# Column-halved last shared-expert unit, with its final store split across two DMA queues

A Trainium2 kernel in raw Bass, reviewed for correctness before it was run.

## The reference

~~~python
import numpy as np
import jax
import jax.numpy as jnp
def _softmax(x, axis=-1):
    return jax.nn.softmax(x, axis=axis)
def _gelu(x):
    return jax.nn.gelu(x, approximate=True)
def _silu(x):
    return jax.nn.silu(x)
def _sigmoid(x):
    return jax.nn.sigmoid(x)
def _layernorm(x, axis=-1, eps=1e-05):
    m = jnp.mean(x, axis=axis, keepdims=True)
    v = jnp.var(x, axis=axis, keepdims=True)
    return (x - m) / jnp.sqrt(v + eps)
def _scatter_add(tgt, idx, src, axis=0):
    return tgt.at[idx].add(src)
def _segment_sum(src, seg, n):
    return jax.ops.segment_sum(src, seg, n)
kernel_name = 'mk_adaln_ffn_d1_seqx_r4_062ded'
def setup_inputs(seed: int=0):
    np.random.seed(seed)
    _w = jnp.asarray
    def _rec_inputs():
        import jax
        import jax.numpy as jnp
        _rk = jax.random.key(seed)
        x = -0.0002071 + 1 * jax.random.normal(jax.random.fold_in(_rk, 1), (64, 64, 256), jnp.float32)
        _lenS = 64 - jax.random.randint(jax.random.fold_in(_rk, 7), (64,), 0, max(1, 64 // 4) + 1, jnp.int32)
        _lenS2 = 64 - jax.random.randint(jax.random.fold_in(_rk, 8), (64,), 0, max(1, 64 // 4) + 1, jnp.int32)
        cond_8 = jax.random.uniform(jax.random.fold_in(_rk, 11), (64, 8), jnp.float32, 0.0, 0.983423)
        return (x, cond_8)
    x, cond_8 = _rec_inputs()
    def _L0_cond_setup():
        import jax, jax.numpy as jnp
        import numpy as np
        R = 16
        ALPHA = 32.0
        SCALING = ALPHA / R
        key = jax.random.key(seed)
        ks = jax.random.split(key, 6)
        B, T, C, O, E = (16, 375, 256, 256, 8)
        x = jax.random.normal(ks[0], (B, T, C), dtype=jnp.float32)
        w = jax.random.uniform(ks[1], (B, E), dtype=jnp.float32)
        W_base = jax.random.normal(ks[2], (O, C), dtype=jnp.float32) * 0.02
        b_base = jax.random.normal(ks[3], (O,), dtype=jnp.float32) * 0.02
        As = jax.random.normal(ks[4], (E, R, C), dtype=jnp.float32) * 0.02
        Bs = jax.random.normal(ks[5], (E, O, R), dtype=jnp.float32) * 0.02
        return {'x': x, 'w': w, 'W_base': W_base, 'b_base': b_base, 'As': As, 'Bs': Bs}
    _L0_cond_all = _L0_cond_setup()
    _L0_cond_in = {k: v for k, v in _L0_cond_all.items() if k in ('W_base', 'b_base', 'As', 'Bs')}
    del _L0_cond_all
    def _L0_ffn_setup():
        import jax, jax.numpy as jnp
        import numpy as np
        B, S, D = (1, 512, 256)
        E, K, F = (8, 2, 352)
        NS = 2
        SCALE = 2.5
        def _swiglu_mlp(x, wg, wu, wd):
            return jax.nn.silu(x @ wg) * (x @ wu) @ wd
        key = jax.random.key(seed)
        ks = jax.random.split(key, 8)
        s = 0.02
        return {'hidden_states': jax.random.normal(ks[0], (B, S, D), jnp.float32), 'gate_w': jax.random.normal(ks[1], (E, D), jnp.float32) * s, 'w_gate': jax.random.normal(ks[2], (E, D, F), jnp.float32) * s, 'w_up': jax.random.normal(ks[3], (E, D, F), jnp.float32) * s, 'w_down': jax.random.normal(ks[4], (E, F, D), jnp.float32) * s, 'sw_gate': jax.random.normal(ks[5], (D, F * NS), jnp.float32) * s, 'sw_up': jax.random.normal(ks[6], (D, F * NS), jnp.float32) * s, 'sw_down': jax.random.normal(ks[7], (F * NS, D), jnp.float32) * s}
    _L0_ffn_all = _L0_ffn_setup()
    _L0_ffn_in = {k: v for k, v in _L0_ffn_all.items() if k in ('gate_w', 'w_gate', 'w_up', 'w_down', 'sw_gate', 'sw_up', 'sw_down')}
    del _L0_ffn_all
    return {'x': x, 'cond_8': cond_8, 'L0_cond_W_base': _L0_cond_in['W_base'], 'L0_cond_b_base': _L0_cond_in['b_base'], 'L0_cond_As': _L0_cond_in['As'], 'L0_cond_Bs': _L0_cond_in['Bs'], 'L0_ffn_gate_w': _L0_ffn_in['gate_w'], 'L0_ffn_w_gate': _L0_ffn_in['w_gate'], 'L0_ffn_w_up': _L0_ffn_in['w_up'], 'L0_ffn_w_down': _L0_ffn_in['w_down'], 'L0_ffn_sw_gate': _L0_ffn_in['sw_gate'], 'L0_ffn_sw_up': _L0_ffn_in['sw_up'], 'L0_ffn_sw_down': _L0_ffn_in['sw_down']}
def reference(x, cond_8, L0_cond_W_base, L0_cond_b_base, L0_cond_As, L0_cond_Bs, L0_ffn_gate_w, L0_ffn_w_gate, L0_ffn_w_up, L0_ffn_w_down, L0_ffn_sw_gate, L0_ffn_sw_up, L0_ffn_sw_down):
    import jax
    import jax.numpy as jnp
    def _L0_cond_ref(x, w, W_base, b_base, As, Bs):
        import jax, jax.numpy as jnp
        import numpy as np
        R = 16
        ALPHA = 32.0
        SCALING = ALPHA / R
        out = jnp.einsum('btc,oc->bto', x, W_base) + b_base
        h = jnp.einsum('btc,erc->bter', x, As)
        lora = jnp.einsum('bter,eor,be->bto', h, Bs, w)
        return out + lora * SCALING
    def _L0_ffn_ref(hidden_states, gate_w, w_gate, w_up, w_down, sw_gate, sw_up, sw_down):
        import jax, jax.numpy as jnp
        import numpy as np
        B, S, D = (1, 512, 256)
        E, K, F = (8, 2, 352)
        NS = 2
        SCALE = 2.5
        def _swiglu_mlp(x, wg, wu, wd):
            return jax.nn.silu(x @ wg) * (x @ wu) @ wd
        identity = hidden_states
        x = hidden_states.reshape(-1, hidden_states.shape[-1])
        T = x.shape[0]
        logits = x.astype(jnp.float32) @ gate_w.astype(jnp.float32).T
        scores = jax.nn.softmax(logits, axis=-1)
        topk_w, topk_i = jax.lax.top_k(scores, K)
        topk_w = topk_w / (topk_w.sum(-1, keepdims=True) + 1e-20) * SCALE
        combine = jnp.zeros((T, E), jnp.float32).at[jnp.arange(T)[:, None], topk_i].set(topk_w)
        g = jax.nn.silu(jnp.einsum('td,edf->etf', x, w_gate)) * jnp.einsum('td,edf->etf', x, w_up)
        expert_out = jnp.einsum('etf,efd->etd', g, w_down)
        y = jnp.einsum('te,etd->td', combine, expert_out).astype(x.dtype)
        y = y.reshape(identity.shape)
        return y + _swiglu_mlp(identity, sw_gate, sw_up, sw_down)
    x = x + _L0_ffn_ref(_L0_cond_ref(x, cond_8, L0_cond_W_base, L0_cond_b_base, L0_cond_As, L0_cond_Bs), L0_ffn_gate_w, L0_ffn_w_gate, L0_ffn_w_up, L0_ffn_w_down, L0_ffn_sw_gate, L0_ffn_sw_up, L0_ffn_sw_down)
    return x
_drawn_inputs = setup_inputs
def setup_inputs(seed=0):
    import zlib
    import numpy as np
    out = dict(_drawn_inputs(seed))
    spreads = {}
    factors = {}
    for name, (base, spread) in spreads.items():
        noise = np.random.default_rng([zlib.crc32(name.encode()), seed]).standard_normal(out[name].shape)
        drawn = base * np.exp(spread * noise) if base else spread * noise
        out[name] = jnp.asarray(drawn.astype(out[name].dtype))
    for name, factor in factors.items():
        out[name] = (out[name] * factor).astype(out[name].dtype)
    return out
~~~

## The kernel before

This version passed the check below.

Parts that the change does not touch are left out, as marked.

~~~python
from contextlib import ExitStack
import concourse.bass as bass
from concourse import mybir
F32 = mybir.dt.float32
F32R = mybir.dt.float32r
BF16 = mybir.dt.bfloat16
F16 = mybir.dt.float16
U16 = mybir.dt.uint16
I32 = mybir.dt.int32
ALU = mybir.AluOpType
ACT = mybir.ActivationFunctionType
AX = mybir.AxisListType
P = 128
TOPK = 2
LORA_SCALING = 2.0
ROUTED_SCALE = 2.5
def adaln_moe(nc, x, cond, w_base, b_base, lora_a, lora_b, gate_w, w_gate, w_up, w_down,
              sw_gate, sw_up, sw_down, out):
    NB, SEQ, D = x.shape
    E, RANK, _ = lora_a.shape
    F = w_gate.shape[2]
    FS = sw_gate.shape[1]
    T = NB * SEQ
    NT = T // P
    K = D // P
    ER = E * RANK
    DX = D + E
    FULL = F // P
    REST = F - FULL * P
    FC = FULL + 1
    NBLK = (TOPK * T + E * (P - 1)) // P
    NBLKP = NBLK + NBLK % 2
    GT = 512
    TG = GT // P
    HT = TG // 2
    NG = T // GT
    GB = GT // SEQ
    SFULL = FS // P
    HALF = FS - SFULL * P
    NC = SFULL + 1
    SW = 2 * FS
    NPG = 5
    NPRE = NPG * NC
    UE = NPRE
    UP = NPRE + NBLK
    TURN = 12
    WARM = 12
    RANK_AT, HOT_AT = 4, 9
    SOON = NT // 2
    N_HOT = 9
    def hot_tiles(u):
        first = [0]
        for w in range(HOT_AT, u + 1):
            first.append(min(first[-1] + (1, 3, 3, 3, 3, 1)[w % NC], NT))
        return range(first[-2], first[-1]) if u >= HOT_AT else range(0)
    LIST_AT = next(u for u in range(HOT_AT, NPRE) if NT - 1 in hot_tiles(u)) + 1
# ... lines 57 to 59 left out
    x1_dram = nc.dram_tensor("x1_halves", (T, 2 * D), U16, kind="Internal").ap()
    base_dram = nc.dram_tensor("base_rows", (NPG * GT, D), F32, kind="Internal").ap()
    y_dram = nc.dram_tensor("y_rows", (TOPK * T + NBLKP * P, D), F32, kind="Internal").ap()
    with ExitStack() as ctx:
        def sb(name, shape, dt=F32, where=ctx):
            return where.enter_context(nc.sbuf_tensor(name, shape, dt))
        def sem(name):
            return ctx.enter_context(nc.semaphore(name))
        bank = [ctx.enter_context(nc.psum_tensor(f"bank{i}", [P, 512], F32)) for i in range(8)]
# ... lines 69 to 116 left out
        GU, DN = K * 2 * F, FC * D
        REC = GU + DN
        HI, LO = 0, E * REC
        PAD = NT // 2
# ... lines 121 to 184 left out
        s_pool = sem("s_pool")
        s_raw, s_word, s_xsh, s_xsl = sem("s_raw"), sem("s_word"), sem("s_xsh"), sem("s_xsl")
        s_G, s_U, s_act, s_g, s_gh, s_gl = (sem(f"s_{n}") for n in ("G", "U", "act", "mul", "gh", "gl"))
        s_D, s_first, s_fin = sem("s_D"), sem("s_first"), sem("s_fin")
        s_res, s_base = sem("s_res"), sem("s_base")
        s_r, s_exp, s_exp_in = sem("s_r"), sem("s_exp"), sem("s_exp_in")
        s_mark, s_sums, s_rank = sem("s_mark"), sem("s_sums"), sem("s_rank")
        s_ids, s_hot, s_perm, s_routed, s_blk = sem("s_ids"), sem("s_hot"), sem("s_perm"), sem("s_routed"), sem("s_blk")
        s_row = [sem(f"s_row{i}") for i in range(3)]
        s_turn = [sem(f"s_turn{i}") for i in range(2)]
        s_rlo, s_rhi, s_rth, s_rtl, s_gT_e = sem("s_rlo"), sem("s_rhi"), sem("s_rth"), sem("s_rtl"), sem("s_gT_e")
        s_y = sem("s_y")
        s_sc = [sem(f"s_sc{i}") for i in range(4)]
        s_acc = [sem(f"s_acc{j}") for j in range(NG)]
        s_mix, s_emix, s_out = sem("s_mix"), sem("s_emix"), sem("s_out")
        block = ctx.enter_context(nc.Block())
        TX, MAIN, HB = bank[0:2], [bank[2], bank[3], bank[4], bank[6]], bank[5]
        G_B, U_B, Y_B = [bank[0], bank[2]], [bank[1], bank[3]], bank[4:6]
        RANK_B, PERM_B = bank[6], bank[7]
        IOTA_AT = (NT + 1) * E
        NB_AT = IOTA_AT + P + NBLKP
        assert NB_AT + E <= 512
        EG, EU, TB, YE = bank[0], bank[1], bank[2], bank[6:8]
        RT_B, TIE_AT = bank[7], NT * E
        RED_AT = TIE_AT + SOON * E
        MAX_AT = RED_AT + SOON
        assert MAX_AT + TG <= 512
        def known(i, below):
            return isinstance(i, int) and i < below
        def unit(j, c):
            return j * NC + c if j < NPG else UP + (j - NPG) * NC + c
        def n_up(u):
            if u < NPRE:
                return u + 1 - (u + 1) // NC
            if u < UP:
                return u + 1 - NPG
            return u + 1 - NPG - (u + 1 - UP) // NC
        def xs_of(j):
            return (j + NPG) % 2 if j < NPG else (1 if (j - NPG) % 2 == 0 else 2)
        def xs_before(j):
            return j - 1 if j == NPG else (j - 2 if j >= 2 and j != NPG + 1 else None)
        def three_pass(pe, o, lh, ll, rh, rl, start, stop, skip=False):
            pe.matmul(o, lh, rh, start=start, stop=False, skip_group_check=skip)
            pe.matmul(o, lh, rl, start=False, stop=False, skip_group_check=skip)
# ... lines 229 to 234 left out
        N_SPART = 6
# ... lines 236 to 239 left out
        N_PART = 4
        TURN_OF = [0, 1, 2, 3, 4, 5, 7, 6]
        @block.sync
        def _(sp):
# ... lines 244 to 254 left out
            def load_shared_dn():
                sp.dma_start(sd_own[:, 0:SFULL, :], sw_down[0:SFULL * P, :].rearrange("(c p) d -> p c d", p=P)
                             ).then_inc(s_sraw[K], 16)
                for h in range(2):
                    sp.dma_start(sd_own[h * HALF:(h + 1) * HALF, SFULL, :], sw_down[SFULL * P:FS, :]).then_inc(s_sraw[K], 16)
            def load_expert(e):
                for w, c in ((w_gate, 0), (w_up, F)):
# ... lines 262 to 267 left out
            def store_x1(i):
                sp.wait_ge(s_half, 2 * (i + 1))
                sp.dma_start(x1_dram[i * GT:(i + 1) * GT, :].rearrange("(t p) d -> p t d", p=P), x1_half[i % 2][:]
                             ).then_inc(s_x1st[i % 2], 16)
            def load_raw(j, to):
                sp.wait_ge(s_x1st[j % 2], 16 * (j // 2 + 1))
                if 1 <= j <= NPG or j >= NPG + 2:
                    sp.wait_ge(s_xsh, 2 * j)
                sp.dma_start_transpose(to[:], x1_dram[j * GT:(j + 1) * GT, :]).then_inc(s_raw, 16)
            def turn_rows(i):
                sp.wait_ge(s_row[i % 3], 16 * (i // 3 + 1))
# ... lines 279 to 311 left out
            def store_base(j):
                sp.wait_ge(s_fin, 2 * (j + 1))
                sp.dma_start(base_dram[j * GT:(j + 1) * GT, :].rearrange("(t p) d -> p t d", p=P), y_sb[:]).then_inc(s_base, 16)
            load_expert(2)
# ... lines 316 to 338 left out
            def load_sums(j):
                start = base_dram if j < NPG else x_rows
                sp.dma_start(acc[j][:], start[j * GT:(j + 1) * GT, :].rearrange("(t p) d -> p t d", p=P)).then_inc(s_acc[j], 16)
                for c in range(TOPK):
                    r = c * T + j * GT
                    sp.dma_start(pick[c][j][:], y_dram[r:r + GT, :].rearrange("(t p) d -> p t d", p=P)).then_inc(s_acc[j], 16)
            def store_own(j):
                for h in range(2):
                    sp.wait_ge(s_fin, 2 * j + h + 1)
                    r = j * GT + h * 2 * P
                    sp.dma_start(out_rows[r:r + 2 * P, :].rearrange("(t p) d -> p t d", p=P), acc[j][:, 2 * h:2 * h + 2, :]
                                 ).then_inc(s_out, 16)
            def store_early(j):
                sp.wait_ge(s_emix, TOPK * TG * (j + 1))
                sp.dma_start(out_rows[j * GT:(j + 1) * GT, :].rearrange("(t p) d -> p t d", p=P), acc[j][:]).then_inc(s_out, 16)
            sp.wait_ge(s_D, UP)
            sp.wait_ge(s_base, 16 * NPG)
            load_raw(NPG + 1, raw_p)
            for i in range(4):
                sp.wait_ge(s_sc[i], 16 * ((NBLK - i + 3) // 4))
            load_sums(NPG)
            load_sums(0)
            load_sums(NPG + 1)
            load_sums(1)
            load_raw(NPG + 2, raw_p)
            load_sums(2)
            load_sums(NPG + 2)
            store_own(NPG)
            load_sums(3)
            store_early(0)
            load_sums(4)
            store_early(1)
            store_early(2)
            store_own(NPG + 1)
            store_early(3)
            store_early(4)
            last = NG - 1
            for n, (first, end) in enumerate(((0, 2), (2, 3), (3, 4))):
                sp.wait_ge(s_fin, 2 * last + n + 1)
                r = last * GT
                sp.dma_start(out_rows[r + first * P:r + end * P, :].rearrange("(t p) d -> p t d", p=P),
                             acc[last][:, first:end, :]).then_inc(s_out, 16)
            sp.wait_ge(s_out, 16 * (2 * (NG - NPG) + 1 + NPG))
        @block.gpsimd
        def _(pool):
            n_pool = [0]
            def link(ins):
                n_pool[0] += 1
                ins.then_inc(s_pool, 1)
                pool.wait_ge(s_pool, n_pool[0])
            pool.memset(spare[:], 0.0)
            link(pool.memset(ident[:], 1.0))
            pool.affine_select(out=ident[:], in_=ident[:], compare_op=ALU.is_equal, fill=0.0, base=0,
                               pattern=[[-1, P]], channel_multiplier=1).then_inc(s_ident, 1)
            small = dict(allow_small_or_imprecise_dtypes=True)
            pool.iota(down_e[:], pattern=[[-1, E]], base=E, channel_multiplier=0, **small)
# ... lines 395 to 409 left out
            def shared_low(i):
                own_ap, hi, lo = shared_part(i)
                pool.wait_ge(s_shi, i + 1)
                pool.tensor_tensor(lo, own_ap, hi.bitcast(F32), ALU.subtract).then_inc(s_slo, 1)
            def routed_low(e):
                for i in range(N_PART):
                    own_ap, hi, lo = routed_part(e, i)
                    pool.wait_ge(s_whi, TURN_OF[e] * N_PART + i + 1)
                    pool.tensor_tensor(lo, own_ap, hi.bitcast(F32), ALU.subtract).then_inc(s_wlo, 1)
            def split_low(j):
                b = xs_of(j)
                for k in range(K):
                    pool.wait_ge(s_xsh, 2 * j + k + 1)
                    pool.tensor_tensor(xs_l[b][:, k, :], xs_w[b][:, k, :], xs_h[b][:, k, :].bitcast(F32),
                                       ALU.subtract).then_inc(s_xsl, 1)
            def split_low_part(j, k, part):
                b, cols = xs_of(j), slice(part * P, (part + 1) * P)
# ... lines 427 to 483 left out
        def _(pe):
# ... lines 485 to 553 left out
            for o in range(K):
                mm = pe.matmul(bank[4][:, D:DX], b_raw[:, o, :], gate_t[:, o * E:(o + 1) * E], start=(o == 0), stop=(o == K - 1))
            mm.then_inc(s_fold, 1)
            for o in range(K):
                mm = pe.matmul(bank[6][:, 4 * E:5 * E], gate_t[:, K * E + o:K * E + o + 1].broadcast_to([P, P]),
                               gate_t[:, o * E:(o + 1) * E], start=(o == 0), stop=(o == K - 1))
            mm.then_inc(s_fold, 1)
            for i in range(NG):
                if i >= 1:
# ... lines 563 to 577 left out
                lora_out(i, 3)
            def into(to, j, col, ready):
                b, w = xs_of(j), slice(col * P, (col + 1) * P)
                for k in range(K):
                    mm = three_pass(pe, to[:, 0:GT], sg_h[:, k, w], sg_l[:, k, w], xs_h[b][:, k, :], xs_l[b][:, k, :],
                                    k == 0, k == K - 1)
                mm.then_inc(ready, 1)
            def gate(j, c):
                u = unit(j, c)
# ... lines 587 to 592 left out
                elif u < NPRE or u > UP + 1:
                    if c == 1:
                        pe.wait_ge(s_gl, u - 1)
                    else:
                        pe.wait_ge(s_act, u - 1)
                into(G_B[c % 2], j, c if c < SFULL else 2 * SFULL, s_G)
            def up(j, c):
                u = unit(j, c)
                if c < SFULL:
                    if 2 <= u < NPRE or u > UP + 1:
                        pe.wait_ge(s_gl, u - 1)
                    into(U_B[c % 2], j, SFULL + c, s_U)
            def down(j, c):
                u, p = unit(j, c), c % 2
                pe.wait_ge(s_gl, u + 1)
                if c == 0 and j >= 1:
                    pe.wait_ge(s_fin, 2 * j)
                for t in range(TG):
                    to = Y_B[t // 2][:, (t % 2) * D:(t % 2 + 1) * D]
# ... lines 612 to 615 left out
                    else:
                        pe.matmul(to, gt_h[p][:, cols], sd_h[:, c, :], start=False, stop=False, skip_group_check=True)
                        mm = pe.matmul(to, gt_h[p][:, cols], sd_l[:, c, :], start=False, stop=True, skip_group_check=True)
                        if t == 1:
                            mm.then_inc(s_first, 1)
                mm.then_inc(s_D, 1)
            def rank():
                pe.wait_ge(s_const, 1)
                pe.wait_ge(s_sums, 1)
                W = (NT + 1) * E
                sums = upto_tile[(NT.bit_length() - 2) % 2]
                pe.matmul(RANK_B[:, 0:W], tri[:], mark[:, PAD:, :].rearrange("p t e -> p (t e)"),
                          start=True, stop=False)
                pe.matmul(RANK_B[:, 0:W], ones[:], sums[:, PAD - 1:, :].rearrange("p t e -> p (t e)"),
                          start=False, stop=True).then_inc(s_rank, 1)
            def permute(t):
                pe.wait_ge(s_hot, t + 1)
                for c in range(TOPK):
                    mm = pe.matmul(PERM_B[:, c * NBLKP:(c + 1) * NBLKP], row_hot[t % N_HOT][:, c, :], blk_hot[t % N_HOT][:, c, :],
                                   start=(t == 0 and c == 0), stop=(t == NT - 1), skip_group_check=True)
                mm.then_inc(s_perm, 1)
            order = [(j, c) for j in range(NG) for c in range(NC)]
            for u, (j, c) in enumerate(order[:NPRE]):
                gate(j, c)
                if u == RANK_AT + 1:
                    rank()
                if u >= 2:
                    down(*order[u - 2])
                for t in hot_tiles(u - 2):
                    permute(t)
                up(j, c)
            down(*order[NPRE - 2])
            pe.wait_ge(s_wlo, N_PART * E)
            pe.wait_ge(s_blk, 1)
            def expert_of(b):
                _, es = nc.values_load_multi_w_load_instructions(
                    blk_e[0:1, bass.ds(b, 1)], engines=[mybir.EngineType.PE], min_val=0, max_val=E - 1,
                    skip_runtime_bounds_check_because="VectorE clips them to E - 1", bass_reorder=False)
                return es[0]
            def e_turn_g(i):
                pe.wait_ge(s_g, i + (UE + 1))
                for c in range(FC):
                    n = P if c < FULL else REST
                    mm = pe.transpose(TB[0:n, c * P:(c + 1) * P], g[:, c * P:c * P + n], ident[:])
                mm.then_inc(s_gT_e, 1)
            def e_gate_up(i, par, e, following):
                pe.wait_ge(s_rtl, i + 1)
                e_next = e
                for to, c, ready in ((EG, 0, s_G), (EU, F, s_U)):
                    for k in range(K):
                        wh, wl = (w_all[:, h, bass.ds(e, 1), k * 2 * F + c:k * 2 * F + c + F]
                                  .rearrange("p e f -> p (e f)") for h in range(2))
                        mm = three_pass(pe, to[:, 0:F], rt_h[par][:, k * P:(k + 1) * P], rt_l[par][:, k * P:(k + 1) * P],
                                        wh, wl, k == 0, k == K - 1)
                    mm.then_inc(ready, 1)
                    if c == 0 and following is not None:
                        e_next = expert_of(following)
                return e_next
            def e_down(i, par, e):
                pe.wait_ge(s_gl, i + (UE + 1))
                if not known(i, 2):
                    pe.wait_ge(s_y, i - 1)
                for c in range(FC):
# ... lines 679 to 684 left out
                    mm = pe.matmul(YE[par][:, 0:D], gt_l[par][0:n, cols], high, start=False, stop=(c == FC - 1),
                                   skip_group_check=True)
                mm.then_inc(s_D, 1)
            def e_step(i, par, e_prev, e, following):
                e_turn_g(i - 1)
# ... lines 690 to 702 left out
            n_turns = (NBLK - 3) // TURN
            with pe.Fori(0, n_turns) as q:
                before, expert = as_kept()
                for s in range(TURN):
                    before, expert = expert, e_step(q * TURN + (2 + s), s % 2, before, expert, q * TURN + (3 + s))
                keep(before, expert)
            i = n_turns * TURN + 2
            before, expert = as_kept()
            for n in range(i, NBLK):
                before, expert = expert, e_step(n, n % 2, before, expert, None if n + 1 == NBLK else n + 1)
            e_turn_g(NBLK - 1)
            for v, (j, c) in enumerate(order[NPRE:]):
                gate(j, c)
                if v >= 2:
                    down(*order[NPRE + v - 2])
                if v == 0:
                    e_down(NBLK - 1, (NBLK - 1) % 2, before)
                up(j, c)
            for last in order[-2:]:
                down(*last)
        @block.scalar
        def _(sc):
            sc.dma_start(a_raw[:], lora_a.rearrange("e r c -> (e r) c")).then_inc(s_da, 16)
            sc.dma_start(cond_in[:], cond).then_inc(s_dcond, 16)
            sc.dma_start(g_raw[:], gate_w).then_inc(s_dg, 16)
            sc.dma_start(b_row[:], b_base.rearrange("(k p) -> k p", p=P)).then_inc(s_dc, 16)
            sc.wait_ge(s_ident, 1)
            sc.activation(spare[0:1, 2:3], ident[0:1, 0:1], ACT.Exp)
            sc.wait_ge(s_aT, 1)
            sc.copy(at_h[:].rearrange("p k r -> p (k r)"), bank[7][:, 0:K * P]).then_inc(s_ath, 1)
            def x_high(i):
                for k in range(K):
                    sc.wait_ge(s_tx, 2 * i + k + 1)
                    sc.copy(xt_h[i % 2][:, k, :], TX[k][:, 0:GT]).then_inc(s_txh, 1)
            def hw_high(i):
                sc.wait_ge(s_hw, i + 1)
                if i >= 1:
                    sc.wait_ge(s_p, TG * i)
                sc.copy(hw_h[:], HB[:, 0:GT]).then_inc(s_hwh, 1)
            def shared_high(i):
                sc.wait_ge(s_sraw[i // 2], 16 * (4, 4, 3)[i // 2])
                own_ap, hi, _ = shared_part(i)
                sc.copy(hi, own_ap).then_inc(s_shi, 1)
            def routed_high(e, i):
                if i == 0:
                    sc.wait_ge(s_wraw[e], 16 * 4)
                own_ap, hi, _ = routed_part(e, i)
                sc.copy(hi, own_ap).then_inc(s_whi, 1)
            def halves(i, h):
                sc.wait_ge(s_x1, TG * (i + 1))
                if i >= 2:
                    sc.wait_ge(s_x1st[i % 2], 16 * (i // 2))
                words = x1[i % 2][:].bitcast(U16).rearrange("p t (d h) -> p t d h", h=2)
                sc.copy(x1_half[i % 2][:, :, h * D:(h + 1) * D], words[:, :, 0:D, h]).then_inc(s_half, 1)
            def word(j, k, h):
                b, before = xs_of(j), xs_before(j)
                sc.wait_ge(s_raw, 16 * (j + 1))
                if before is not None:
                    sc.wait_ge(s_G, unit(before, NC - 1) + 1)
                words = xs_w[b][:, k, :].bitcast(U16).rearrange("p (t h) -> p t h", h=2)
                sc.copy(words[:, :, h], (raw if j <= NPG else raw_p)[:, 2 * h + k, :]).then_inc(s_word, 1)
            def split_high(j, k):
                b = xs_of(j)
                sc.wait_ge(s_word, 4 * j + 2 * k + 2)
                sc.copy(xs_h[b][:, k, :], xs_w[b][:, k, :]).then_inc(s_xsh, 1)
            def split(j, k):
                word(j, k, 0)
# ... lines 770 to 772 left out
            sc.wait_ge(s_gT, 1)
            sc.copy(gate_t[:], bank[6][:, 0:K * (E + 1)]).then_inc(s_gate, 1)
            sc.wait_ge(s_cT, 1)
            sc.copy(w_er[:], bank[7][:, K * P:K * P + NB]).then_inc(s_wer, 1)
            for k in range(K):
                sc.wait_ge(s_fold, k + 1)
                sc.copy(wa_h[:, k, :], bank[2 + k][:, 0:DX]).then_inc(s_wah, 1)
            def second_factor():
                sc.wait_ge(s_fold, K + 1)
                sc.copy(b_h[:], bank[4][:, 0:DX]).then_inc(s_bh, 1)
                sc.wait_ge(s_fold, K + 2)
                sc.copy(bias[:, D:DX], bank[6][:, 4 * E:5 * E]).then_inc(s_bg, 1)
            def router_exp(i):
                sc.wait_ge(s_exp_in, i + 1)
# ... lines 787 to 806 left out
                    split(0, i - 5)
            router_exp(NG - 1)
            sc.activation(spare[0:1, 2:3], ident[0:1, 0:1], ACT.Silu)
            def silu(j, c):
                u = unit(j, c)
                sc.wait_ge(s_G, u + 1)
                if u >= 1:
                    sc.wait_ge(s_g, u)
                if c < SFULL:
                    sc.activation(act[:], G_B[c % 2][:, 0:GT], ACT.Silu).then_inc(s_act, 1)
                else:
                    sc.activation(act[HALF:P, :], G_B[c % 2][0:HALF, 0:GT], ACT.Silu).then_inc(s_act, 1)
            def g_high(j, c):
                u, n = unit(j, c), P if c < SFULL else HALF
                sc.wait_ge(s_g, u + 1)
                if u >= 2:
                    sc.wait_ge(s_D, u if u == UP else u - 1)
                sc.copy(gt_h[c % 2][0:n, :], (U_B if c < SFULL else G_B)[c % 2][0:n, 0:GT]).then_inc(s_gh, 1)
            def r_word_high(i):
                sc.wait_ge(s_turn[i % 2], 16 * (i // 2 + 1))
                if i >= 2:
                    sc.wait_ge(s_U, n_up(UE + i - 2))
                words = rt_w[i % 2][:].bitcast(U16).rearrange("p (k s h) -> p k s h", k=K, h=2)
                sc.copy(words[:, :, :, 1], turned[i % 2][:, K:2 * K, :]).then_inc(s_rhi, 1)
            def r_high(i):
                sc.wait_ge(s_rlo, i + 1)
                sc.wait_ge(s_rhi, i + 1)
                sc.copy(rt_h[i % 2][:], rt_w[i % 2][:]).then_inc(s_rth, 1)
            def e_high(i):
                sc.wait_ge(s_gT_e, i + 1)
                sc.copy(gt_h[i % 2][:, 0:FC * P], TB[:, 0:FC * P]).then_inc(s_gh, 1)
            def e_silu(i):
                sc.wait_ge(s_G, UE + i + 1)
                sc.wait_ge(s_g, UE + i)
                sc.activation(act[:, 0:F], EG[:, 0:F], ACT.Silu).then_inc(s_act, 1)
            silu(0, 0)
            halves(NG - 1, 0)
# ... lines 844 to 861 left out
                    r_high(0)
            r_word_high(1)
            e_silu(0)
            r_high(1)
            for i in range(1, NBLK):
                if i + 1 < NBLK:
                    r_word_high(i + 1)
                e_high(i - 1)
                if i + 1 < NBLK:
                    r_high(i + 1)
                if 8 <= i < 14:
                    k, n = divmod(i - 8, 3)
                    if n < 2:
                        word(NPG, k, n)
                    else:
                        split_high(NPG, k)
                e_silu(i)
            e_high(NBLK - 1)
            for u in range(UP, UP + (NG - NPG) * NC):
                j, c = NPG + (u - UP) // NC, (u - UP) % NC
                silu(j, c)
                g_high(j, c)
                if c in (1, 2) and j + 1 < NG:
                    split(j + 1, c - 1)
        @block.vector
        def _(v):
            v.wait_ge(s_dcond, 16)
            v.tensor_scalar(cond_er[:].rearrange("b (e r) -> b e r", e=E),
                            cond_in[:].rearrange("b (e r) -> b e r", r=1).broadcast_to([NB, E, RANK]),
                            LORA_SCALING, None, ALU.mult).then_inc(s_cond, 1)
            v.wait_ge(s_ath, 1)
            v.tensor_tensor(at_l[:].rearrange("p k r -> p (k r)"), bank[7][:, 0:K * P],
                            at_h[:].rearrange("p k r -> p (k r)").bitcast(F32), ALU.subtract).then_inc(s_atl, 1)
            def x_low(i, k):
                v.wait_ge(s_txh, 2 * i + k + 1)
                v.tensor_tensor(xt_l[i % 2][:, k, :], TX[k][:, 0:GT], xt_h[i % 2][:, k, :].bitcast(F32),
                                ALU.subtract).then_inc(s_txl, 1)
            def lora_weigh(i):
                v.wait_ge(s_H, i + 1)
                if i == 0:
                    v.wait_ge(s_wer, 1)
                w = w_er[:, i * GB:(i + 1) * GB].rearrange("p (b o) -> p b o", o=1).broadcast_to([P, GB, SEQ])
                v.tensor_tensor(HB[:, 0:GT].rearrange("p (b o) -> p b o", b=GB),
                                HB[:, 0:GT].rearrange("p (b o) -> p b o", b=GB), w, ALU.mult).then_inc(s_hw, 1)
            def hw_low(i):
                v.wait_ge(s_hwh, i + 1)
                v.tensor_tensor(hw_l[:], HB[:, 0:GT], hw_h[:].bitcast(F32), ALU.subtract).then_inc(s_hwl, 1)
            def add_bias(i, t):
                v.wait_ge(s_p, TG * i + t + 1)
# ... lines 911 to 919 left out
            for k in range(K):
                v.wait_ge(s_wah, k + 1)
                v.tensor_tensor(wa_l[:, k, :], bank[2 + k][:, 0:DX], wa_h[:, k, :].bitcast(F32),
                                ALU.subtract).then_inc(s_wal, 1)
            count = [0]
            def link(ins, cost=2):
# ... lines 926 to 931 left out
            def logits_less_max(i):
# ... lines 933 to 936 left out
                v.tensor_tensor(pos[:, rows_of, :], of, most.rearrange("p (t o) -> p t o", o=1)
                                .broadcast_to([P, TG, E]), ALU.subtract).then_inc(s_exp_in, 1)
            chance = RT_B[:, 0:NT * E].rearrange("p (t e) -> p t e", e=E)
            def routing(first, end):
                n = end - first
                def part(a):
# ... lines 943 to 947 left out
                v.wait_ge(s_const, 1)
                v.wait_ge(s_exp, end // TG)
                total, p = RT_B[:, RED_AT:RED_AT + n], part(chance)
                tie = RT_B[:, TIE_AT:TIE_AT + n * E].rearrange("p (t e) -> p t e", e=E)
# ... lines 952 to 1070 left out
            def mul(j, c):
                u = unit(j, c)
                v.wait_ge(s_act, u + 1)
                if c < SFULL:
                    v.wait_ge(s_U, n_up(u))
                    v.tensor_tensor(U_B[c % 2][:, 0:GT], U_B[c % 2][:, 0:GT], act[:], ALU.mult).then_inc(s_g, 1)
                else:
                    v.tensor_tensor(G_B[c % 2][0:HALF, 0:GT], G_B[c % 2][HALF:P, 0:GT], act[HALF:P, :], ALU.mult
                                    ).then_inc(s_g, 1)
            def g_low(j, c):
                u, p = unit(j, c), c % 2
                v.wait_ge(s_gh, u + 1)
                if c < SFULL:
                    v.tensor_tensor(gt_l[p][:], U_B[p][:, 0:GT], gt_h[p][:].bitcast(F32), ALU.subtract).then_inc(s_gl, 1)
                else:
                    v.tensor_tensor(gt_h[p][HALF:P, :], G_B[p][0:HALF, 0:GT], gt_h[p][0:HALF, :].bitcast(F32),
                                    ALU.subtract).then_inc(s_gl, 1)
            def final(j, to):
                for h in range(2):
                    if h == 0:
                        v.wait_ge(s_first, j + 1)
                    else:
                        v.wait_ge(s_D, unit(j, NC - 1) + 1)
                    if j == NG - 1 and h == 1:
                        for t in range(2):
                            v.tensor_tensor(to[:, 2 + t, :], Y_B[1][:, t * D:(t + 1) * D], to[:, 2 + t, :], ALU.add
                                            ).then_inc(s_fin, 1)
                    else:
                        rows_of = to[:, 2 * h:2 * h + 2, :].rearrange("p t d -> p (t d)")
                        v.tensor_tensor(rows_of, Y_B[h][:, 0:2 * D], rows_of, ALU.add).then_inc(s_fin, 1)
            def base(j):
                v.wait_ge(s_res, 16 * (j + 1))
                final(j, y_sb)
            def r_word_low(i):
                v.wait_ge(s_turn[i % 2], 16 * (i // 2 + 1))
                if i >= 2:
                    v.wait_ge(s_U, n_up(UE + i - 2))
                words = rt_w[i % 2][:].bitcast(U16).rearrange("p (k s h) -> p k s h", k=K, h=2)
                v.tensor_copy(words[:, :, :, 0], turned[i % 2][:, 0:K, :]).then_inc(s_rlo, 1)
            def r_low(i):
                v.wait_ge(s_rth, i + 1)
                v.tensor_tensor(rt_l[i % 2][:], rt_w[i % 2][:], rt_h[i % 2][:].bitcast(F32), ALU.subtract
                                ).then_inc(s_rtl, 1)
            todo, place = routing(SOON, NT), places()
            steps_at = {0: (0, 6), 1: (2, 5), 2: (2, 1000), 4: (0, 6), 5: (3, 6), 6: (0, 6), 7: (3, 7), 8: (3, 1000)}
            for u in range(NPRE):
                j, c = divmod(u, NC)
                mul(j, c)
                tiles = list(hot_tiles(u))
                early, late = steps_at.get(u, (0, 0))
                if tiles and 0 < c < SFULL:
                    hots(tiles.pop(0))
# ... lines 1123 to 1134 left out
            def e_mul(i):
                v.wait_ge(s_act, UE + i + 1)
                v.wait_ge(s_U, n_up(UE + i))
                if i >= 1:
                    v.wait_ge(s_gT_e, i)
                v.tensor_tensor(g[:, 0:F], EU[:, 0:F], act[:, 0:F], ALU.mult).then_inc(s_g, 1)
            def e_low(i):
                v.wait_ge(s_gh, UE + i + 1)
                v.tensor_tensor(gt_l[i % 2][:, 0:FC * P], TB[:, 0:FC * P], gt_h[i % 2][:, 0:FC * P].bitcast(F32),
                                ALU.subtract).then_inc(s_gl, 1)
            def e_y(i):
                v.wait_ge(s_D, UE + i + 1)
                if i < 4:
                    v.wait_ge(s_base, 16 * NPG)
# ... lines 1149 to 1166 left out
            e_y(NBLK - 1)
            def mix(j, to, picks, counted, before, some_of):
                for n in some_of:
                    c, t = divmod(n, TG)
                    if c == 1:
                        v.wait_ge(counted, before + t + 1)
                    v.scalar_tensor_tensor(out=to[:, t, :], in0=picks[c][:, t, :], scalar=top_w[c][:, j * TG + t:j * TG + t + 1],
                                           in1=to[:, t, :], op0=ALU.mult, op1=ALU.add).then_inc(counted, 1)
            def sums(j, first, end):
                v.wait_ge(s_acc[j], 16 * (1 + TOPK))
                counted, before = (s_emix, TOPK * TG * j) if j < NPG else (s_mix, TOPK * TG * (j - NPG))
                mix(j, acc[j], [pick[c][j] for c in range(TOPK)], counted, before, range(first, end))
            one_at = {(5, 3): (5, 4), (5, 4): (0, 2), (5, 5): (0, 3), (6, 1): (1, 3), (6, 2): (6, 0), (6, 3): (6, 5),
                      (6, 4): (2, 3), (6, 5): (2, 4), (7, 1): (3, 5), (7, 2): (7, 4), (7, 3): (4, 3)}
            sums_at = {(5, 2): [(5, 0, 4)], (5, 3): [(5, 5, 8), (0, 0, 2)], (5, 5): [(0, 4, 8)],
                       (6, 0): [(1, 0, 3)], (6, 1): [(1, 4, 8)], (6, 2): [(6, 1, 5)], (6, 3): [(6, 6, 8), (2, 0, 3)],
                       (6, 5): [(2, 5, 8), (3, 0, 2)], (7, 0): [(3, 2, 5)], (7, 1): [(3, 6, 8), (7, 0, 4)],
                       (7, 2): [(7, 5, 8), (4, 0, 3)], (7, 3): [(4, 4, 8)]}
            for n in range((NG - NPG) * NC):
                j, c = NPG + n // NC, n % NC
                mul(j, c)
                if (j, c) in one_at:
                    of, first = one_at[(j, c)]
                    sums(of, first, first + 1)
                g_low(j, c)
                if c == 0 and j > NPG:
                    v.wait_ge(s_mix, TOPK * TG * (j - NPG))
                    final(j - 1, acc[j - 1])
                for some_of in sums_at.get((j, c), []):
                    sums(*some_of)
            v.wait_ge(s_mix, TOPK * TG * (NG - NPG))
            final(NG - 1, acc[NG - 1])
_INS = ['x', 'cond_8', 'L0_cond_W_base', 'L0_cond_b_base', 'L0_cond_As', 'L0_cond_Bs', 'L0_ffn_gate_w',
        'L0_ffn_w_gate', 'L0_ffn_w_up', 'L0_ffn_w_down', 'L0_ffn_sw_gate', 'L0_ffn_sw_up', 'L0_ffn_sw_down']
def kernel(**inputs):
    import numpy as _np
    import concourse.bacc as _bacc
    from concourse import mybir as _mybir
    from concourse.bass_utils import run_bass_kernel_spmd as _run
    nc = _bacc.Bacc("TRN2", target_bir_lowering=False, num_devices=1)
    arrays, args = {}, []
    for name in _INS:
        a = _np.ascontiguousarray(inputs[name])
        arrays[f"in_{name}_dram"] = a
        args.append(nc.dram_tensor(f"in_{name}_dram", a.shape, _mybir.dt.from_np(a.dtype), kind="ExternalInput").ap())
    args.append(nc.dram_tensor("out_0_dram", inputs['x'].shape, _mybir.dt.float32, kind="ExternalOutput").ap())
    adaln_moe(nc, *args)
    r = _run(nc, [arrays], core_ids=[0])
    return r.results[0]["out_0_dram"]
~~~

## The change

The last unit of the last row group has no later work to hide behind, so its silu-multiply, high/low split and down projection are cut into two 256-column halves. VectorE, ScalarE and TensorE can then work on different halves at the same time. The first half's product goes to the idle up bank and the second half's product stays in the gate bank, so no two engines need the same PSUM bank. One of the three closing output stores moves to ScalarE's DMA queue so that it is issued alongside the stores from the sync queue.

~~~diff
--- before.py
+++ after.py
@@ -31,8 +31,9 @@
     NBLK = (TOPK * T + E * (P - 1)) // P
     NBLKP = NBLK + NBLK % 2
     GT = 512
     TG = GT // P
+    HC = GT // 2
     HT = TG // 2
     NG = T // GT
     GB = GT // SEQ
     SFULL = FS // P
@@ -199,8 +200,9 @@
         s_mix, s_emix, s_out = sem("s_mix"), sem("s_emix"), sem("s_out")
         block = ctx.enter_context(nc.Block())
         TX, MAIN, HB = bank[0:2], [bank[2], bank[3], bank[4], bank[6]], bank[5]
         G_B, U_B, Y_B = [bank[0], bank[2]], [bank[1], bank[3]], bank[4:6]
+        LAST_B = [U_B[(NC - 1) % 2], G_B[(NC - 1) % 2]]
         RANK_B, PERM_B = bank[6], bank[7]
         IOTA_AT = (NT + 1) * E
         NB_AT = IOTA_AT + P + NBLKP
         assert NB_AT + E <= 512
@@ -372,9 +374,9 @@
             store_own(NPG + 1)
             store_early(3)
             store_early(4)
             last = NG - 1
-            for n, (first, end) in enumerate(((0, 2), (2, 3), (3, 4))):
+            for n, (first, end) in ((0, (0, 2)), (2, (3, 4))):
                 sp.wait_ge(s_fin, 2 * last + n + 1)
                 r = last * GT
                 sp.dma_start(out_rows[r + first * P:r + end * P, :].rearrange("(t p) d -> p t d", p=P),
                              acc[last][:, first:end, :]).then_inc(s_out, 16)
@@ -633,8 +635,19 @@
                 for c in range(TOPK):
                     mm = pe.matmul(PERM_B[:, c * NBLKP:(c + 1) * NBLKP], row_hot[t % N_HOT][:, c, :], blk_hot[t % N_HOT][:, c, :],
                                    start=(t == 0 and c == 0), stop=(t == NT - 1), skip_group_check=True)
                 mm.then_inc(s_perm, 1)
+            def down_last():
+                j, c = NG - 1, NC - 1
+                u, p = unit(j, c), c % 2
+                for h in range(2):
+                    pe.wait_ge(s_gl, u + 1 + h)
+                    for t in range(2 * h, 2 * h + 2):
+                        to = Y_B[h][:, (t % 2) * D:(t % 2 + 1) * D]
+                        cols = slice(t * P, (t + 1) * P)
+                        pe.matmul(to, gt_h[p][:, cols], sd_h[:, c, :], start=False, stop=False, skip_group_check=True)
+                        mm = pe.matmul(to, gt_h[p][:, cols], sd_l[:, c, :], start=False, stop=True, skip_group_check=True)
+                    mm.then_inc((s_first, s_D)[h], 1)
             order = [(j, c) for j in range(NG) for c in range(NC)]
             for u, (j, c) in enumerate(order[:NPRE]):
                 gate(j, c)
                 if u == RANK_AT + 1:
@@ -717,10 +730,10 @@
                     down(*order[NPRE + v - 2])
                 if v == 0:
                     e_down(NBLK - 1, (NBLK - 1) % 2, before)
                 up(j, c)
-            for last in order[-2:]:
-                down(*last)
+            down(*order[-2])
+            down_last()
         @block.scalar
         def _(sc):
             sc.dma_start(a_raw[:], lora_a.rearrange("e r c -> (e r) c")).then_inc(s_da, 16)
             sc.dma_start(cond_in[:], cond).then_inc(s_dcond, 16)
@@ -821,8 +834,13 @@
                 sc.wait_ge(s_g, u + 1)
                 if u >= 2:
                     sc.wait_ge(s_D, u if u == UP else u - 1)
                 sc.copy(gt_h[c % 2][0:n, :], (U_B if c < SFULL else G_B)[c % 2][0:n, 0:GT]).then_inc(s_gh, 1)
+            def g_high_last(h):
+                u, p, cols = unit(NG - 1, NC - 1), (NC - 1) % 2, slice(h * HC, (h + 1) * HC)
+                sc.wait_ge(s_g, u + 1 + h)
+                sc.wait_ge(s_D, u - 1)
+                sc.copy(gt_h[p][0:HALF, cols], LAST_B[h][0:HALF, cols]).then_inc(s_gh, 1)
             def r_word_high(i):
                 sc.wait_ge(s_turn[i % 2], 16 * (i // 2 + 1))
                 if i >= 2:
                     sc.wait_ge(s_U, n_up(UE + i - 2))
@@ -876,14 +894,20 @@
                     else:
                         split_high(NPG, k)
                 e_silu(i)
             e_high(NBLK - 1)
-            for u in range(UP, UP + (NG - NPG) * NC):
+            for u in range(UP, UP + (NG - NPG) * NC - 1):
                 j, c = NPG + (u - UP) // NC, (u - UP) % NC
                 silu(j, c)
                 g_high(j, c)
                 if c in (1, 2) and j + 1 < NG:
                     split(j + 1, c - 1)
+            silu(NG - 1, NC - 1)
+            for h in range(2):
+                g_high_last(h)
+            sc.wait_ge(s_fin, 2 * (NG - 1) + 2)
+            r = (NG - 1) * GT + 2 * P
+            sc.dma_start(out_rows[r:r + P, :].rearrange("(t p) d -> p t d", p=P), acc[NG - 1][:, 2:3, :]).then_inc(s_out, 16)
         @block.vector
         def _(v):
             v.wait_ge(s_dcond, 16)
             v.tensor_scalar(cond_er[:].rearrange("b (e r) -> b e r", e=E),
@@ -1100,8 +1124,17 @@
                         v.tensor_tensor(rows_of, Y_B[h][:, 0:2 * D], rows_of, ALU.add).then_inc(s_fin, 1)
             def base(j):
                 v.wait_ge(s_res, 16 * (j + 1))
                 final(j, y_sb)
+            def mul_last(h):
+                u, p, cols = unit(NG - 1, NC - 1), (NC - 1) % 2, slice(h * HC, (h + 1) * HC)
+                v.wait_ge(s_act, u + 1)
+                v.tensor_tensor(LAST_B[h][0:HALF, cols], G_B[p][HALF:P, cols], act[HALF:P, cols], ALU.mult).then_inc(s_g, 1)
+            def g_low_last(h):
+                u, p, cols = unit(NG - 1, NC - 1), (NC - 1) % 2, slice(h * HC, (h + 1) * HC)
+                v.wait_ge(s_gh, u + 1 + h)
+                v.tensor_tensor(gt_h[p][HALF:P, cols], LAST_B[h][0:HALF, cols], gt_h[p][0:HALF, cols].bitcast(F32),
+                                ALU.subtract).then_inc(s_gl, 1)
             def r_word_low(i):
                 v.wait_ge(s_turn[i % 2], 16 * (i // 2 + 1))
                 if i >= 2:
                     v.wait_ge(s_U, n_up(UE + i - 2))
@@ -1181,9 +1214,9 @@
             sums_at = {(5, 2): [(5, 0, 4)], (5, 3): [(5, 5, 8), (0, 0, 2)], (5, 5): [(0, 4, 8)],
                        (6, 0): [(1, 0, 3)], (6, 1): [(1, 4, 8)], (6, 2): [(6, 1, 5)], (6, 3): [(6, 6, 8), (2, 0, 3)],
                        (6, 5): [(2, 5, 8), (3, 0, 2)], (7, 0): [(3, 2, 5)], (7, 1): [(3, 6, 8), (7, 0, 4)],
                        (7, 2): [(7, 5, 8), (4, 0, 3)], (7, 3): [(4, 4, 8)]}
-            for n in range((NG - NPG) * NC):
+            for n in range((NG - NPG) * NC - 1):
                 j, c = NPG + n // NC, n % NC
                 mul(j, c)
                 if (j, c) in one_at:
                     of, first = one_at[(j, c)]
@@ -1193,8 +1226,12 @@
                     v.wait_ge(s_mix, TOPK * TG * (j - NPG))
                     final(j - 1, acc[j - 1])
                 for some_of in sums_at.get((j, c), []):
                     sums(*some_of)
+            for h in range(2):
+                mul_last(h)
+            for h in range(2):
+                g_low_last(h)
             v.wait_ge(s_mix, TOPK * TG * (NG - NPG))
             final(NG - 1, acc[NG - 1])
 _INS = ['x', 'cond_8', 'L0_cond_W_base', 'L0_cond_b_base', 'L0_cond_As', 'L0_cond_Bs', 'L0_ffn_gate_w',
         'L0_ffn_w_gate', 'L0_ffn_w_up', 'L0_ffn_w_down', 'L0_ffn_sw_gate', 'L0_ffn_sw_up', 'L0_ffn_sw_down']
~~~

## The check

The check is the build for the chip, then a run in the instruction-level simulator with its race detector on. The run must end, and the outputs must be finite and agree with the reference within bounds. The ways it can end:

A. it passes
B. a data race: two accesses to the same memory (SBUF, PSUM or DRAM) that nothing orders, a PSUM bank conflict among them
C. a semaphore race: a wait that different increments can meet, or an increment or clear that is not ordered with a wait and can change what the wait sees
D. deadlock or hang: instructions wait on each other for ever, whether the build finds the cycle, the simulator stops, or the run times out
E. NaN or inf turns up in an output or on the way
F. wrong values: finite, but they differ from the reference by more than the check allows
G. a read of memory that was never written or still holds another tile's data, or an access out of bounds
H. the build refuses the kernel: no space, an operand or instruction that the hardware rules do not allow, or a check of the builder such as low-precision accumulation
I. the chip stops the program with an error

## The review, before the run

Sizes: NG=8, NC=6, NPG=5, NBLK=71, UP=101. The last unit is `unit(7,5)` = 118 with p=1. `LAST_B` is therefore [bank 3, bank 2], and HC=256.

**Bank 3 as a new destination (least trusted place).** `mul_last(0)` writes bank 3, which unit 116 last used as `U_B[1]`.
- PE: `up(7,3)` wrote it, and VectorE's own `s_U` wait for unit 116 covers that. `up(7,5)` does nothing because c is not below SFULL, so PE never returns to the bank.
- ScalarE: `g_high(7,3)` read it before `silu(7,5)` in ScalarE's stream. `v.wait_ge(s_act, u + 1)` (119) needs that silu.
- VectorE: `g_low(7,3)` read it. `mul(7,4)` follows and raises `s_g` to 118, which silu 118 waits for before it raises `s_act` to 119. The order closes through in-order completion. The old code already relies on this: `pool.memset(spare[:], 0.0)` has no increment of its own.

**Bank 2.** Gate 118 fills it, and silu reads partitions 0-63 and raises `s_act`. Both `mul_last` calls read partitions 64-127 after that, and `mul_last(1)` overwrites only columns 256-511 of partitions 0-63.

**Bank overlap between engines.**
- `g_high_last(0)` reads bank 3 while `mul_last(1)` works in bank 2.
- `g_high_last(1)` reads bank 2 only after `s_g` reaches 120, while `g_low_last(0)` reads bank 3.
- `g_low_last(1)` waits for `s_gh` at 120.
- PE is in banks 4 and 5 throughout.
- `final` reads bank 4 after `s_first`, while PE may be writing bank 5.

**`gt_h[1]`.** The previous reader is down(116), which raises `s_D` to 117. `sc.wait_ge(s_D, u - 1)` waits for exactly 117. `g_low_last` inherits that order through `s_gh`. While PE reads columns 0-255 for h=0, ScalarE and VectorE write columns 256-511, so the regions are disjoint.

**Counts.** `s_g`, `s_gh` and `s_gl` each stand at 118 after unit 117, and the halves take them to 119 and 120. All three consumers wait for `u + 1 + h`. `s_first` reaches 8, which equals j+1. `s_D` reaches 119, which equals `unit(j, NC - 1) + 1`. Nobody reads a later value of these counters.

**Deadlock.**
- VectorE issues both multiplies before waiting on `s_gh`.
- ScalarE needs `s_g` and down(116), and down(116) needs only `s_gl` at 117.
- PE's order is gate 118, down 116, down 117, `down_last`.
- ScalarE's closing wait on `s_fin` is its last and blocks nothing upstream.

**Shortened loops.** The ScalarE and VectorE loops now stop at (7,4). `one_at` and `sums_at` have no entry for (7,5), `split` happens only at c of 1 or 2, and `final(j - 1)` only at c=0. Nothing is dropped, and `s_mix` still reaches 24.

**Down projection.** `Y_B[h]` with t in {2h, 2h+1} matches the old `Y_B[t // 2]`. The stacked hi/lo rows against `sd_h` and `sd_l` and the start/stop flags match the old `else` branch.

**Output.** `s_fin` goes 15, 16, 17 for tiles 0-1, 2 and 3.
- SP stores on 15 and 17.
- ScalarE waits for 2*7+2 = 16 and stores tile 2 at row 3840.
- The three row ranges are disjoint and cover 3584-4095.
- `s_out` gets 4 + 5 + 3 = 12 stores, which is 192, and SP waits for 16*(6+1+5) = 192. Two queues now feed one semaphore, but the only wait is for the full total. The Trainium skill's page "DMA: Bandwidth & Descriptors" says that only the full count shows the data has landed, and here no partial count is used.

**Legality.** The new VectorE operations keep the old partition starts (64 to 0 and 0 to 64). Each has one PSUM and one SBUF input, which respects the one-PSUM-input rule on the skill page "PSUM — Partial Sum Buffer". The dtypes are unchanged, and all names come from the enclosing scope.

**Numerics.** Each element goes through the same operations in the same order, so the results should not change.

What doubt remains is the detector's view of the bank 3 reuse and of `s_out` fed from two queues.

Chances: A 0.88, B 0.05, C 0.02, D 0.015, E 0.005, F 0.01, G 0.005, H 0.01, I 0.005.

Forecast: A

## The result

The version passed the check. It also gave the right result on a Trainium2 chip.

## An earlier try

An earlier version of this change failed with a data race:

~~~text
PsumBankConflict: PSUM bank conflict (core 0): DVE WRITE(bank2) and the earlier Activation READ(bank2) both use PSUM bank 2, partitions 0-31, and nothing orders them: the earlier instruction is Activation instruction #527 and engine DVE is only synchronized with Activation instructions through #526. Two engines may not access one 2048-byte PSUM bank within the same 32-partition quadrant at the same time, reads included and whether or not their bytes overlap (here partitions 0-63 on Activation and 0-63 on DVE): the bank is one single-ported RAM per partition and the hardware does not arbitrate. On trn2 the NEFF runs to completion and NRT reports TRAINIUM_NC_ERROR_TYPE_PSUM_COLLISION (NRT_EXEC_COMPLETED_WITH_ERR, code 1004), a colliding read can return corrupted data and a colliding Activation or DVE write is mostly dropped; measured for every pairing of a PE write, an Activation read or write and a DVE read or write in one block, clean across quadrants and across banks. Order the two with a semaphore wait, or put them on different banks. (neuron-cc's scheduler fences such pairs, in a pass concourse does not run; Tile serializes the accesses to each PSUM bank.)
[cut]
~~~

From that version to this one:

~~~diff
--- before.py
+++ after.py
@@ -195,18 +195,19 @@
         s_turn = [sem(f"s_turn{i}") for i in range(2)]
         s_rlo, s_rhi, s_rth, s_rtl, s_gT_e = sem("s_rlo"), sem("s_rhi"), sem("s_rth"), sem("s_rtl"), sem("s_gT_e")
         s_y = sem("s_y")
         s_sc = [sem(f"s_sc{i}") for i in range(4)]
         s_acc = [sem(f"s_acc{j}") for j in range(NG)]
         s_mix, s_emix, s_out = sem("s_mix"), sem("s_emix"), sem("s_out")
         block = ctx.enter_context(nc.Block())
         TX, MAIN, HB = bank[0:2], [bank[2], bank[3], bank[4], bank[6]], bank[5]
         G_B, U_B, Y_B = [bank[0], bank[2]], [bank[1], bank[3]], bank[4:6]
+        LAST_B = [U_B[(NC - 1) % 2], G_B[(NC - 1) % 2]]
         RANK_B, PERM_B = bank[6], bank[7]
         IOTA_AT = (NT + 1) * E
         NB_AT = IOTA_AT + P + NBLKP
         assert NB_AT + E <= 512
         EG, EU, TB, YE = bank[0], bank[1], bank[2], bank[6:8]
         RT_B, TIE_AT = bank[7], NT * E
         RED_AT = TIE_AT + SOON * E
         MAX_AT = RED_AT + SOON
         assert MAX_AT + TG <= 512
@@ -828,28 +829,23 @@
                     sc.activation(act[:], G_B[c % 2][:, 0:GT], ACT.Silu).then_inc(s_act, 1)
                 else:
                     sc.activation(act[HALF:P, :], G_B[c % 2][0:HALF, 0:GT], ACT.Silu).then_inc(s_act, 1)
             def g_high(j, c):
                 u, n = unit(j, c), P if c < SFULL else HALF
                 sc.wait_ge(s_g, u + 1)
                 if u >= 2:
                     sc.wait_ge(s_D, u if u == UP else u - 1)
                 sc.copy(gt_h[c % 2][0:n, :], (U_B if c < SFULL else G_B)[c % 2][0:n, 0:GT]).then_inc(s_gh, 1)
-            def silu_last(h):
-                u, p, cols = unit(NG - 1, NC - 1), (NC - 1) % 2, slice(h * HC, (h + 1) * HC)
-                sc.wait_ge(s_G, u + 1)
-                sc.wait_ge(s_g, u)
-                sc.activation(act[HALF:P, cols], G_B[p][0:HALF, cols], ACT.Silu).then_inc(s_act, 1)
             def g_high_last(h):
                 u, p, cols = unit(NG - 1, NC - 1), (NC - 1) % 2, slice(h * HC, (h + 1) * HC)
                 sc.wait_ge(s_g, u + 1 + h)
                 sc.wait_ge(s_D, u - 1)
-                sc.copy(gt_h[p][0:HALF, cols], G_B[p][0:HALF, cols]).then_inc(s_gh, 1)
+                sc.copy(gt_h[p][0:HALF, cols], LAST_B[h][0:HALF, cols]).then_inc(s_gh, 1)
             def r_word_high(i):
                 sc.wait_ge(s_turn[i % 2], 16 * (i // 2 + 1))
                 if i >= 2:
                     sc.wait_ge(s_U, n_up(UE + i - 2))
                 words = rt_w[i % 2][:].bitcast(U16).rearrange("p (k s h) -> p k s h", k=K, h=2)
                 sc.copy(words[:, :, :, 1], turned[i % 2][:, K:2 * K, :]).then_inc(s_rhi, 1)
             def r_high(i):
                 sc.wait_ge(s_rlo, i + 1)
                 sc.wait_ge(s_rhi, i + 1)
@@ -899,20 +895,19 @@
                         split_high(NPG, k)
                 e_silu(i)
             e_high(NBLK - 1)
             for u in range(UP, UP + (NG - NPG) * NC - 1):
                 j, c = NPG + (u - UP) // NC, (u - UP) % NC
                 silu(j, c)
                 g_high(j, c)
                 if c in (1, 2) and j + 1 < NG:
                     split(j + 1, c - 1)
-            for h in range(2):
-                silu_last(h)
+            silu(NG - 1, NC - 1)
             for h in range(2):
                 g_high_last(h)
             sc.wait_ge(s_fin, 2 * (NG - 1) + 2)
             r = (NG - 1) * GT + 2 * P
             sc.dma_start(out_rows[r:r + P, :].rearrange("(t p) d -> p t d", p=P), acc[NG - 1][:, 2:3, :]).then_inc(s_out, 16)
         @block.vector
         def _(v):
             v.wait_ge(s_dcond, 16)
             v.tensor_scalar(cond_er[:].rearrange("b (e r) -> b e r", e=E),
@@ -1126,24 +1121,24 @@
                                             ).then_inc(s_fin, 1)
                     else:
                         rows_of = to[:, 2 * h:2 * h + 2, :].rearrange("p t d -> p (t d)")
                         v.tensor_tensor(rows_of, Y_B[h][:, 0:2 * D], rows_of, ALU.add).then_inc(s_fin, 1)
             def base(j):
                 v.wait_ge(s_res, 16 * (j + 1))
                 final(j, y_sb)
             def mul_last(h):
                 u, p, cols = unit(NG - 1, NC - 1), (NC - 1) % 2, slice(h * HC, (h + 1) * HC)
-                v.wait_ge(s_act, u + 1 + h)
-                v.tensor_tensor(G_B[p][0:HALF, cols], G_B[p][HALF:P, cols], act[HALF:P, cols], ALU.mult).then_inc(s_g, 1)
+                v.wait_ge(s_act, u + 1)
+                v.tensor_tensor(LAST_B[h][0:HALF, cols], G_B[p][HALF:P, cols], act[HALF:P, cols], ALU.mult).then_inc(s_g, 1)
             def g_low_last(h):
                 u, p, cols = unit(NG - 1, NC - 1), (NC - 1) % 2, slice(h * HC, (h + 1) * HC)
                 v.wait_ge(s_gh, u + 1 + h)
-                v.tensor_tensor(gt_h[p][HALF:P, cols], G_B[p][0:HALF, cols], gt_h[p][0:HALF, cols].bitcast(F32),
+                v.tensor_tensor(gt_h[p][HALF:P, cols], LAST_B[h][0:HALF, cols], gt_h[p][0:HALF, cols].bitcast(F32),
                                 ALU.subtract).then_inc(s_gl, 1)
             def r_word_low(i):
                 v.wait_ge(s_turn[i % 2], 16 * (i // 2 + 1))
                 if i >= 2:
                     v.wait_ge(s_U, n_up(UE + i - 2))
                 words = rt_w[i % 2][:].bitcast(U16).rearrange("p (k s h) -> p k s h", k=K, h=2)
                 v.tensor_copy(words[:, :, :, 0], turned[i % 2][:, 0:K, :]).then_inc(s_rlo, 1)
             def r_low(i):
                 v.wait_ge(s_rth, i + 1)
~~~

## Which parts matter

Each of these was run through the same check:

- the change without its part at lines 637 to 722 (from `order = [(j, c) for j in range(NG) for c in range(NC)]`) of the kernel before: failed with a data race ("RaceCondition: Single-core race (core 0) / READ(gt_h1) without proper synchronization with prior op WRITE(gt_h1) which is Activation instruction #528, but this READ is only synchronized with Activation instructions through #527. / Prior Instruction I-6743 : ACT TensorCopy wait:S[s_D]>=117 out=[dt.float32r@gt_h1_set+256:[[512, 64], [1, 256]]] in=[dt.float32@bank2_set+256:[[512, 64], [1, 256]]]  update:S[s_gh]++1")

## Why

The change cuts unit 118 (j=7, c=5, p=1) into two column halves. Three orderings carry it.

**PSUM banks.** Here `G_B[1]` is bank 2 and `U_B[1]` is bank 3. The earlier try kept both halves in bank 2 and split the silu as well. It failed with a bank conflict between a VectorE write and an Activation read on partitions 0-63 of bank 2.

The two instructions can be counted out.
- In the run with a part left out, Activation #528 copies from bank 2 at column 256. That is `g_high_last(1)`, so #527 is `g_high_last(0)` and #526 is the silu.
- The earlier try's ScalarE code before that point is unchanged, so there #526 is `silu_last(0)` and #527 is `silu_last(1)`.
- `mul_last(0)` waited for `s_act` at `u + 1 + h`, which is 119 and covers only #526. It wrote bank 2 while `silu_last(1)` could still be reading it.

The columns were disjoint, but the rule goes by bank and quadrant.

The passing version has one `silu(NG - 1, NC - 1)`, and both multiplies follow it through `v.wait_ge(s_act, u + 1)`. `LAST_B = [U_B[(NC - 1) % 2], G_B[(NC - 1) % 2]]` sends half 0 to bank 3 and half 1 to bank 2. This matters for the next pair: `g_high_last(0)` can start once `s_g` is 119 and reads bank 3, while `mul_last(1)` may still be writing bank 2. With the single silu but both halves in bank 2, that pair would be unordered by the same rule (not run).

`g_high_last(1)` needs `s_g` = 120, so it enters bank 2 after `mul_last(1)`. `g_low_last(0)`, which may run at that time, is in bank 3. `g_low_last(1)` waits for `s_gh` = 120.

**Reuse of bank 3.** Its last user was unit 116.
- PE's write to it was waited for by unit 116's `mul`, through `s_U`.
- ScalarE's `g_high` read of it raised `s_gh` to 117, which VectorE's `g_low` for that unit waited for.
- `up(7,5)` writes nothing, because its body is under `if c < SFULL:`.

**`gt_h[1]`.** ScalarE and VectorE overwrite it after down of unit 116, by `sc.wait_ge(s_D, u - 1)`. The tool text shows this wait as `S[s_D]>=117`.

On the read side, `down_last` waits `pe.wait_ge(s_gl, u + 1 + h)` for each half. The run without the part at lines 637 to 722 decides this point. There PE kept the old `down`, which waits once, for `s_gl` at 119, and then reads all four row tiles. That wait reaches `g_low_last(0)` and so only `g_high_last(0)` (#527). Reading the upper columns raced with #528's write of `gt_h1`. The producers' split therefore needs a consumer wait that covers the second half as well.

**Counts and stores.** `s_g`, `s_gh` and `s_gl` each end at 120, where an unsplit unit would leave 119; the visible waits that follow the split use `u + 1 + h`. `s_first` ends at 8 and `s_D` at 119, as `final` expects. `s_fin` takes 15, 16 and 17. SP stores on 15 and 17, and ScalarE stores tile 2 on 16. The twelve output stores give 192, which is SP's closing total. Had the sync loop kept its middle entry, tile 2 would have been stored twice from two queues (not run).

**Numbers.** Each element goes through the same multiply, copy, subtract and matmul pair as in the old code.

**Not settled.** No run tests bank 3 without the single silu, the single silu without bank 3, or the ScalarE store alone. The earlier report is also cut, so whether it went on to name the `g_high_last(0)` pair is unknown. No timing is shown.

## On a chip

A simulator pass leaves open how the engines really overlap in time; here the result states that the version also came out right on a Trainium2 chip. The Trainium skill's page "PSUM — Partial Sum Buffer" says a collision can return wrong data near the edge of the overlap even without an error being raised, so the bank safety rests on the semaphore order in the code and not on one clean chip run.

## The review in hindsight

The forecast was right. The deciding step was the bank-by-bank walk: "`g_high_last(0)` reads bank 3 while `mul_last(1)` works in bank 2" and "`g_high_last(1)` reads bank 2 only after `s_g` reaches 120". The earlier try collided in bank 2 too, on a silu read and a multiply's write, a pair that the review's paragraph on bank 2 orders. The line "All three consumers wait for `u + 1 + h`" names the wait whose loss the run with a part left out turned into a race on `gt_h1`.

One argument was weaker than it needed to be. For VectorE's own read of bank 3 the review said the order "closes through in-order completion" and supported that with `pool.memset(spare[:], 0.0)`, a GpSimd instruction that says nothing about VectorE. For ScalarE's read, which the review ordered by ScalarE's stream and `s_act`, a direct semaphore was in view: ScalarE's copy for unit 116 raises `s_gh`, and VectorE's `g_low` for the same unit waits `v.wait_ge(s_gh, u + 1)` before any `mul_last`. With that line cited, the remaining doubt about bank 3 could have been smaller.

## What to carry to other kernels

When a unit is cut into column halves so that engines can overlap, disjoint columns do not separate them in PSUM: list bank and quadrant for every pair that can now run at once, and check that each such pair is in different banks or quadrants or is ordered by a semaphore wait, and that a newly used bank is free of its earlier users. Split the consumer's wait along with the producers, because a consumer that still waits once for the first half's count can read the second half too early. Then recount each semaphore that now rises once per half against every later wait.
